# A change to a kernel

A Trainium2 kernel in raw Bass. Each change is traced through the code before it is run; then its result is given, and at the end why.

## The inputs

The reference program's inputs, by name, type and shape:

~~~text
x: float32 [8, 112, 512]
ctx_2048: float32 [8, 375, 512]
itok_BxS_0_1023: int32 [8, 112]
L0_attn_q1_w: float32 [512, 512]
L0_attn_k1_w: float32 [512, 512]
L0_attn_q2_w: float32 [512, 512]
L0_attn_k2_w: float32 [512, 512]
L0_attn_v_w: float32 [512, 512]
L0_attn_o_w: float32 [512, 512]
L0_attn_lambda_param: float32 [16]
L0_xattn_W_kvc: float32 [512, 128]
L0_xattn_W_dq: float32 [512, 192]
L0_xattn_W_uq: float32 [192, 2048]
L0_xattn_W_qr: float32 [192, 1024]
L0_xattn_W_uk: float32 [128, 2048]
L0_xattn_W_kr: float32 [128, 64]
L0_xattn_W_uv: float32 [128, 2048]
L0_xattn_W_o: float32 [2048, 512]
L0_ffn_w_gate: float32 [1408, 512]
L0_ffn_w_up: float32 [1408, 512]
L0_ffn_w_down: float32 [512, 1408]
L0_ffn_up_reorder_index: int32 [512]
L0_ffn_down_reorder_index: int32 [1408]
~~~

## The kernel

This version passes the check below. Parts that the changes do not touch are left out, as marked.

~~~python
from contextlib import ExitStack
import numpy as np
import concourse.bass as bass
from concourse import mybir
ALU = mybir.AluOpType
ACT = mybir.ActivationFunctionType
F32 = mybir.dt.float32
BF16 = mybir.dt.bfloat16
I32 = mybir.dt.int32
U32 = mybir.dt.uint32
AX = mybir.AxisListType
P = 128
B, T, D = 8, 112, 512
DC = D // P
NH, HD = 16, 32
HG = 4
NJ = NH // HG
NPROJ = 5
LK = 375
KTILES, KROWS = 3, 125
KVC, QC, ROPE, XHD = 128, 192, 64, 128
# ... lines 22 to 29 left out
F = 1408
FC = F // P
FCH = [(0, 512), (512, 512), (1024, 384)]
# ... lines 33 to 38 left out
        self.eng, self.sem, self.base, self.n = eng, sem, 0, 0
# ... lines 40 to 61 left out
class Pieces:
# ... lines 63 to 66 left out
        self.pieces = [piece for unit in self.units for piece in unit]
# ... lines 68 to 78 left out
    def first(self, u):
        return sum(len(unit) for unit in self.units[:u])
# ... lines 81 to 87 left out
    def load(self, pool, u, order, a):
        if u >= 2:
            pool.wait_ge(self.scaled, self.first(u - 1))
# ... lines 91 to 95 left out
        else:
            pool.dma_start(raw[:], a["w_down"][u - FC]).then_inc(landed, 16)
    def inverse(self, dve, p):
        u, m, at, width = self.pieces[p]
        if u >= FC and m > 0:
            return
        if m == 0:
            dve.wait_ge(self.raw_in[u % 2], self.landed(u))
        src = self.raw[u % 2][:, at:at + width] if u < FC else self.raw[u % 2][:]
        wsc, inv = self.wsc[self.slot(p)], self.inv[self.slot(p)]
        self.chain(dve.tensor_reduce(self.amax[:], src, AX.X, ALU.max, apply_absolute_value=True))
        self.chain(dve.tensor_scalar(wsc[:], self.per_max[:], self.amax[:], None, ALU.mult))
        dve.reciprocal(inv[:], wsc[:]).then_inc(self.inv_set, 1)
    def scale(self, act, p):
        u, m, at, width = self.pieces[p]
        act.wait_ge(self.inv_set, self.inverses(p))
        if p > 0:
            act.wait_ge(self.quant, p)
        src, inv = self.raw[u % 2][:, at:at + width], self.inv[self.slot(p)]
        act.activation(self.mag[:, 0:width], src, ACT.Copy, scale=inv[:, 1:2])
        act.activation(self.summ[:, 0:width], src, ACT.Copy, scale=inv[:, 0:1]).then_inc(self.scaled, 1)
# ... lines 117 to 133 left out
def build(nc, a, out):
# ... lines 135 to 137 left out
    with top:
        def sem(name):
            return top.enter_context(nc.semaphore(name))
# ... lines 141 to 174 left out
        rows_rot = sem("rows_rot")
        pool_chain = sem("pool_chain")
        count = Chain(nc.gpsimd, pool_chain)
        def gather_keys(pool, b):
            half = b % 2
            for t in range(NT):
                pool.indirect_dma_start(rows_kv[half][:, t, :], None, table[:],
                                        bass.IndirectOffsetOnAxis(row_idx[:, b * NT + t:b * NT + t + 1], 0))\
                    .then_inc(rows_in[half], 16)
        def rotate_keys(pool, b):
            half = b % 2
            pool.wait_ge(rows_in[half], 16 * NT * (b // 2 + 1))
            if b > 0:
                pool.wait_ge(rows_rot, b)
            k = rows_kv[half][:, :, KVC:KW].rearrange("p t (s r) -> p t s r", s=2)
            pool.tensor_tensor(turned[:, :, 0, :], k[:, :, 1, :], sin_q[:, :, 0, :], ALU.mult)
            count(pool.tensor_tensor(turned[:, :, 1, :], k[:, :, 0, :], sin_q[:, :, 1, :], ALU.mult))
            count(pool.tensor_tensor(k, k, cos_q[:], ALU.mult))
            pool.tensor_tensor(k, k, turned[:], ALU.add).then_inc(rows_rot, 1)
# ... lines 194 to 205 left out
        def normalise_x(dve, before, step, done=None):
# ... lines 207 to 209 left out
            for b in bs:
                last = dve.tensor_scalar(x_all[:, b, :], x_all[:, b, :], mv[:, b, 0:1], rstd[:, b:b + 1],
                                         ALU.subtract, ALU.mult)
                if done is not None:
                    last.then_inc(done, 1)
            if done is None:
                chain(last)
        w_in = keep("w_in", [P, NPROJ * DC * D])
        wqk = w_in[:, 0:4 * DC * D].rearrange("p (j m c n) -> p j m c n", j=NJ, m=4, c=DC)
        w_v = w_in[:, 4 * DC * D:NPROJ * DC * D].rearrange("p (c n) -> p c n", c=DC)
        wvo = w_in[:, 0:4 * DC * D].rearrange("p (h n) -> p h n", h=NH)
        early = w_in[:, 4 * DC * D:NPROJ * DC * D]
        wuv_t = early.rearrange("p (h n) -> p h n", h=NH)
        with ExitStack() as st:
# ... lines 224 to 227 left out
            V, PAIRS = NPROJ - 1, B // 2
            PER_PAIR = 2 * NJ
            STEPS = PAIRS * PER_PAIR
            SETS = STEPS // 2
            LAST_P = 2 * SETS - 3
            ctx_t = [rows_kv[k][:].rearrange("p t n -> p (t n)")[:, 0:DC * LK].rearrange("p (c n) -> p c n", c=DC)
                     for k in range(2)]
            down_flat = down_w[:].bitcast(F32).rearrange("p c n -> p (c n)")
            wuk_t = down_flat[:, 0:NH * KVC].rearrange("p (h n) -> p h n", h=NH)
            UQ_FIRST = 12
            x_flat = x_full[:].rearrange("p b d -> p (b d)")
            wuq_lo = x_flat[:, 0:UQ_FIRST * QC]
            spare = x_flat[:, UQ_FIRST * QC:]
            wkvc_t, wkr = spare[:, 0:D], spare[:, D:D + ROPE]
            seg_k, seg_f, row_base = (spare[:, 2 * D + k * B * NT:2 * D + (k + 1) * B * NT] for k in range(3))
            seg_k = seg_k.bitcast(I32)
            seg_i = spare[0:T, 3 * D:3 * D + B * NG].bitcast(I32)
            wuq_hi = down_flat[:, NH * KVC:NH * KVC + (NH - UQ_FIRST) * QC]
            order = sb("order", [P, FC], I32)
            per_max = sb("per_max", [P, 2])
            wkvx = sb("wkvx", [P, DC, KW])
# ... lines 249 to 254 left out
            w_out = sb("w_out", [P, DC, D])
            x_t = [sb(f"x_t{k}", [P, DC, 2 * T]) for k in range(2)]
            qk = [sb(f"qk{k}", [P, 4, 2, T]) for k in range(2)]
            v = [sb(f"v{k}", [T, D]) for k in range(2)]
# ... lines 259 to 261 left out
            o_t = [sb(f"o_t{k}", [P, NJ, T]) for k in range(4)]
            lam = sb("lam", [T, NJ, HG])
# ... lines 264 to 266 left out
            pieces = Pieces(sb, sem, chain, ident, identb, per_max)
# ... lines 268 to 273 left out
            drain_dve = sem("ab_drain_dve")
            join_in = sem("join_in")
# ... lines 276 to 282 stand in the diff
            xt_in = [sem(f"xt_in{k}") for k in range(2)]
            ctx_in = [sem(f"ctx_in{k}") for k in range(2)]
            pads_set = sem("ab_pads_set")
# ... lines 286 to 289 left out
            wo_in = [sem(f"wo_in{j}") for j in range(NJ)]
# ... lines 291 to 300 left out
            def of(s):
                pair, i = divmod(s, PER_PAIR)
                return 2 * pair + i % 2, i // 2
            def in_front(s):
                pair, i = divmod(s, PER_PAIR)
                if i < 2:
# ... lines 307 to 321 stand in the diff
            def put(name, at, letter):
                nonlocal drained_by
                place[name, at] = len(drained_by)
                drained_by += letter
# ... lines 326 to 351 stand in the diff
                return drained_by[n], drained_by[:n + 1].count(drained_by[n])
            def ring_bank(name, *at):
                return ring[:, place[name, at] % 2, :]
# ... lines 355 to 361 stand in the diff
                for t_, n_ in ((ident, "ident"), (identb, "identb"), (per_max, "per_max"), (off_mask, "off_mask"),
                               (rope_k, "rope_k"), (row_c, "row_c")):
# ... lines 364 to 378 stand in the diff
                sp.dma_start(cos_q[:], a["cos_q"]).then_inc(cs_in, 16)
                sp.dma_start(sin_q[:], a["sin_q"]).then_inc(cs_in, 16)
                sp.dma_start(wdq[:], a["w_dq"]).then_inc(xwq_in, 16)
                def store_keys(b):
                    half = b % 2
                    sp.wait_ge(keys_rot, b + 1)
                    sp.dma_start(table_rows[b, 0:LK].rearrange("(k p) n -> p k n", k=KTILES),
                                 key_rows[half][:]).then_inc(table_out[half], 16)
                def store_mean(b):
                    if b == B - 1:
                        sp.wait_ge(drain_act, drains_until(place["M", ()])[1])
# ... lines 390 to 392 left out
                def load_context(b):
                    sp.wait_ge(fill, filled("K", b - 2, 1))
# ... lines 395 to 409 stand in the diff
                    if i == PER_PAIR - 2 and 0 < pair + 1 < PAIRS - 1:
                        sp.wait_ge(fill, filled("P", s - 1))
                        sp.dma_start(x_t[pair % 2][:], a["x_t"][pair + 2]).then_inc(xt_in[pair % 2], 16)
                    if pair == PAIRS - 1 and i % 2 == 0:
# ... lines 414 to 416 left out
                    if s == STEPS - 6:
# ... lines 418 to 424 left out
            def _(pool):
                pool.dma_start(order[:], a["order"]).then_inc(ord_in, 16)
                pool.memset(mean_row[:], 0.0).then_inc(pads_set, 1)
                pool.memset(ones[:], 1.0).then_inc(pads_set, 1)
                pool.wait_ge(ord_in, 16)
                for u in range(2):
                    pieces.load(pool, u, order, a)
                def rotate(b):
                    who, value = drains_until(place["K", (b, 1)])
                    pool.wait_ge(drain_act, value)
                    if b > 0:
                        pool.wait_ge(keys_rot, b)
                    k = key_rows[b % 2][:, :, KVC:KW].rearrange("p t (s r) -> p t s r", s=2)
                    pool.tensor_tensor(rot[:, :, 0, :], k[:, :, 1, :], rope_k[:, :, 1, 0, :], ALU.mult)
                    count(pool.tensor_tensor(rot[:, :, 1, :], k[:, :, 0, :], rope_k[:, :, 1, 1, :], ALU.mult))
                    count(pool.tensor_tensor(k, k, rope_k[:, :, 0], ALU.mult))
                    pool.tensor_tensor(k, k, rot, ALU.add).then_inc(keys_rot, 1)
# ... lines 442 to 453 stand in the diff
                for half in range(2):
# ... lines 455 to 463 stand in the diff
                def bank(name, *at):
                    n = place[name, at]
# ... lines 466 to 472 left out
                def project(s):
                    n, e = divmod(s + 2, 2)
# ... lines 475 to 482 stand in the diff
                            mm = pe.matmul(r[:, i * 2 * T:(i + 1) * 2 * T], wqk[:, j, 2 * e + i, c, :],
                                           x_t[pair % 2][:, c, :], start=(c == 0), stop=(c == DC - 1))
                    mm.then_inc(fill, 1)
                def project_values(b):
# ... lines 487 to 489 left out
                    for c in range(DC):
                        mm = pe.matmul(r[0:T, :], x_t[b // 2 % 2][:, c, b % 2 * T:(b % 2 + 1) * T], w_v[:, c, :],
                                       start=(c == 0), stop=(c == DC - 1))
                    mm.then_inc(fill, 1)
                def scores(s):
                    n, e = divmod(s, 2)
# ... lines 496 to 522 left out
                def join_heads(b):
                    pair, e = divmod(b, 2)
                    pe.wait_ge(o_out, PER_PAIR * (pair + 1) - 1 + e)
                    r = bank("J", b)
                    for j in range(NJ):
                        mm = pe.matmul(r[0:T, :], o_t[b % 4][:, j, :], w_out[:, j, :],
                                       start=(j == 0), stop=(j == NJ - 1))
                    mm.then_inc(fill, 1)
                def keys(b, part):
                    half = b % 2
                    r = bank("K", b, part)
                    if part == 0:
                        pe.wait_ge(ctx_in[half], 16 * (b // 2 + 1))
                        if b == 0:
                            stored("W")
                            pe.wait_ge(wkvc_in, 16)
                    for i, k in enumerate((0, 1) if part == 0 else (2,)):
                        for c in range(DC):
                            mm = pe.matmul(r[0:KROWS, i * KW:(i + 1) * KW], ctx_t[half][:, c, k * KROWS:(k + 1) * KROWS],
                                           wkvx[:, c, :], start=(c == 0), stop=(c == DC - 1))
                    if part == 0 and b > 0:
                        mm = sum_keys(b - 1, r)
                    mm.then_inc(fill, 1)
                def sum_keys(b, r):
                    if b == 0:
                        pe.wait_ge(pads_set, 2)
                    stored("K", b, 1)
# ... lines 550 to 553 left out
                def piece(p):
                    pieces.transpose(pe, p, bank("G", p)).then_inc(fill, 1)
                def join_queries(k):
# ... lines 557 to 559 left out
                    for h in range(2):
                        head = 2 * k + h
                        w, at = (wuq_lo, head * QC) if head < UQ_FIRST else (wuq_hi, (head - UQ_FIRST) * QC)
                        for n, first in ((h, at), (2 + h, at + P - h * ROPE)):
                            mm = pe.matmul(r[:, n * P:(n + 1) * P], w[:, first:first + P], wuk_t[:, head, :],
                                           start=True, stop=True)
                    mm.then_inc(fill, 1)
                def join_values(h):
                    if h == 0:
                        pe.wait_ge(wuv_in, 16)
                    if h % 4 == 0:
                        pe.wait_ge(wo_in[h // 4], 16)
                    pe.matmul(bank("O", h), wuv_t[:, h, :], wvo[:, h, :], start=True, stop=True).then_inc(fill, 1)
# ... lines 573 to 575 left out
                for c in range(DC):
                    mm = pe.matmul(r[:, c * ROPE:(c + 1) * ROPE], wkvc_t[:, c * P:(c + 1) * P], wkr,
                                   start=True, stop=True)
# ... lines 579 to 586 stand in the diff
                    if front is not None:
                        kind, at = front
                        if kind == "V":
                            project_values(*at)
                        elif kind == "J":
                            if at[0] == 0:
                                pe.wait_ge(w_out_in, 16)
                            join_heads(*at)
                        elif kind == "K":
                            keys(*at)
                        else:
                            sum_keys(B - 1, bank("M")).then_inc(fill, 1)
                    if s > 0:
# ... lines 600 to 619 stand in the diff
                def drain(name, *at):
                    act.wait_ge(fill, filled(name, *at))
                    return ring_bank(name, *at)
                def store_chunks(s):
                    n, e = divmod(s + 2, 2)
                    r = drain("P", s)
                    for i in range(2):
                        ins = act.activation(qk[n % 2][:, 2 * e + i],
                                             r[:, i * 2 * T:(i + 1) * 2 * T].rearrange("p (b t) -> p b t", b=2),
                                             ACT.Copy, scale=1.0 if i else HD ** -0.5)
# ... lines 630 to 632 left out
                def store_keys(b, part):
                    half = b % 2
                    r = drain("K", b, part)
                    if part == 0:
                        if b >= 2:
                            act.wait_ge(table_out[half], 16 * (b // 2))
                        if b > 0:
                            store_mean(b - 1, r).then_inc(mean_out, 1)
                        tiles = slice(0, 2)
                    else:
                        tiles = slice(2, 3)
                    n = (tiles.stop - tiles.start) * KW
                    act.activation(key_rows[half][:, tiles, :], r[0:KROWS, 0:n].rearrange("p (k n) -> p k n", n=KW),
                                   ACT.Copy).then_inc(drain_act, 1)
                def store_mean(b, r):
                    if b > 0:
                        act.wait_ge(mean_stored, 16 * b)
                    return act.activation(mean_row[:, 0:KVC], r[0:1, 2 * KW:2 * KW + KVC], ACT.Copy, scale=1.0 / LK)
# ... lines 651 to 659 left out
                def store_att(s):
                    act.wait_ge(att_turn, s + 1)
                    if s > 0:
                        act.wait_ge(pv_mm, s)
                    act.activation(att_t[:], att_ps[:, 0:HG * T].rearrange("p (r t) -> p r t", r=HG),
                                   ACT.Copy).then_inc(att_out, 1)
# ... lines 666 to 669 left out
                def store_piece(p):
                    u, m, at, width = pieces.pieces[p]
                    r = drain("G", p)
                    src = r.bitcast(BF16)[:, 0:width].rearrange("p (h n) -> p h n", n=P)
                    chunk = u if u < FC else u - FC
                    cols = slice(chunk * P, (chunk + 1) * P)
                    if u < FC:
# ... lines 677 to 681 left out
                    if u < FC or m == 0:
# ... lines 683 to 691 left out
                def store_product(h):
                    act.activation(wvo[:, h, :], drain("O", h), ACT.Copy).then_inc(drain_act, 1)
                store_chunks(-2)
# ... lines 695 to 705 stand in the diff
                    if front is not None and front[0] == "V":
                        store_values(*front[1])
                    elif front is not None and front[0] == "K":
                        store_keys(*front[1])
                    elif front is not None and front[0] == "M":
# ... lines 711 to 734 stand in the diff
                def top(s):
                    dve.wait_ge(score_mm, s + 1)
# ... lines 737 to 749 left out
                def add_y(b):
                    dve.wait_ge(fill, filled("J", b))
                    x_b = x_all[:, b, :]
                    chain(dve.tensor_tensor(x_b, x_b, ring_bank("J", b)[0:T, :], ALU.add))
                    dve.nop().then_inc(drain_dve, 1)
                    chain(dve.bn_stats(stats[:, b, :], x_b))
                def round_piece(p):
                    if p >= 2:
                        dve.wait_ge(fill, filled("G", p - 2))
                    pieces.round(dve, p)
                def rows_to_gather():
                    chain(dve.tensor_copy(seg_f, seg_k))
                    chain(dve.tensor_scalar(seg_f, seg_f, row_c[:, 0:1], 0.0, ALU.add, ALU.max))
                    chain(dve.tensor_scalar(seg_f, seg_f, float(LK - 1), row_c[:, 1:2], ALU.min, ALU.mult))
                    chain(dve.tensor_tensor(row_idx[:], seg_f, row_base, ALU.add))
# ... lines 765 to 793 stand in the diff
                return st.enter_context(nc.sbuf_tensor(name, shape, dt))
            def ps(name, shape, dt=F32):
                return st.enter_context(nc.psum_tensor(name, shape, dt))
            NCH = len(FCH)
            HT_CHUNKS = ((0, 6), (6, FC))
            LAST_CHUNKS = tuple((at // P, (at + n) // P) for at, n in FCH)
            LAST = B - 1
            hid, ysum = early[0:T, 0:F], early[0:T, F:F + D]
            wqr = sb("wqr", [P, NH // 4, 3, P])
            q_n = sb("q_n", [P, NG, NH, GQ])
            q_r = sb("q_r", [P, NT, NH, GQ])
            k_n = sb("k_n", [P, NG * GK])
            k_r = sb("k_r", [P, NT, 2, GK])
            xb_t = sb("xb_t", [P, DC, T])
# ... lines 808 to 812 left out
            oc_t = sb("oc_t", [P, NH, NG, GQ])
            windowed = sb("windowed", [T, B * NG])
            mask_rows = mask[:].rearrange("t g k -> t (g k)")
            xy, xmag = mask_rows[:, 0:D], mask_rows[:, D:2 * D]
            xq = sb("xq", [T, D], BF16)
            xq_t = sb("xq_t", [P, DC, T], BF16)
# ... lines 819 to 827 left out
            hq_t = sb("hq_t", [P, FC, T], BF16)
# ... lines 829 to 833 left out
            pads_set = sem("pads_set")
# ... lines 835 to 852 left out
            def parts(b):
                keys, ahead, ffn = b + 1 < B, b + 2 < B, b > 0
                if b < 0:
                    return (("XT", "A"), ("QC", "A"), ("QR", "DD"), ("QN", "AAAA"), ("KT", "AAA"),
                            ("XT1", "A"), ("QC1", "A"), ("QR1", "DD"), ("QN1", "AAAA"))
# ... lines 858 to 865 stand in the diff
                for name_, letters_ in parts(turn_):
                    place[turn_, name_] = len(drained_by)
# ... lines 868 to 883 left out
            def _(pool):
                def hidden(f):
                    if f == LAST:
                        for n, (at, width) in enumerate(FCH[:-1]):
                            pool.wait_ge(gu_set, 2 * NCH * f + 2 * n + 2)
# ... lines 889 to 891 left out
                        return
                    pool.wait_ge(silu_out, f + 1)
# ... lines 894 to 901 stand in the diff
                        gather_keys(pool, b + 2)
                    if b > 0:
                        hidden(b - 1)
                    if b + 2 < B:
                        rotate_keys(pool, b + 2)
            @block.tensor
            def _(pe):
                drains = {"A": drain_act, "D": drain_dve}
# ... lines 910 to 918 left out
                def turn_x(b, name, batch):
                    r = bank(b, name)
                    for c in range(DC):
                        mm = pe.transpose(r[:, c * T:(c + 1) * T], x_all[:, batch, c * P:(c + 1) * P], ident[0:T, 0:T])
                    mm.then_inc(fill, 1)
                def make_qc(b, name, xt):
                    r = bank(b, name)
                    stored(b, xt)
                    for j in range(2):
                        for c in range(DC):
                            mm = pe.matmul(r[:, j * T:(j + 1) * T], wdq[:, c, j * P:(j + 1) * P], xb_t[:, c, :],
                                           start=(c == 0), stop=(c == DC - 1))
# ... lines 931 to 947 left out
                def turn_keys(b, batch):
# ... lines 949 to 956 left out
                    for t in range(NT):
                        for part in (slice(0, GK), slice(GK, P)):
                            mm = pe.matmul(r[part, t * GK:(t + 1) * GK], rows[part, t, KVC:KW], ident[part, part],
# ... lines 960 to 993 left out
                def join_heads(b):
                    r = bank(b, "Y")
                    stored(b, "PV", 3)
                    for h in range(NH):
                        mm = pe.matmul(r[0:T, :], oc_t[:, h].rearrange("p g q -> p (g q)"), wvo[:, h, :], start=(h == 0), stop=(h == NH - 1))
                    mm.then_inc(fill, 1)
                def turn_rounded_x(b):
                    r = bank(b, "XQ")
                    pe.wait_ge(xq_set, b)
                    for c in range(DC):
# ... lines 1004 to 1006 left out
                def gate_up(b, n):
                    at, width = FCH[n]
                    if n == 0:
                        stored(b, "XQ")
                    for m, w in enumerate((gate_w, up_w)):
                        r = bank(b, f"G{n}", m)
                        for c in range(DC):
                            mm = pe.matmul(r[0:T, 0:width], xq_t[:, c, :], w[:, c, at:at + width],
                                           start=(c == 0), stop=(c == DC - 1))
                        mm.then_inc(fill, 1)
                def turn_hidden(b, k, first, end, name="HT"):
                    r = bank(b, name, k)
                    for c in range(first, end):
                        at = (c - first) * P
                        mm = pe.transpose(r.bitcast(BF16)[:, at:at + T], hq[:, c * P:(c + 1) * P], identb[0:T, 0:T])
                    mm.then_inc(fill, 1)
                def down(b, chunks, name="DN", turned="HT"):
                    r = bank(b, name)
                    for k, (first, end) in enumerate(chunks):
                        stored(b, turned, k)
                        for c in range(first, end):
                            mm = pe.matmul(r[0:T, :], hq_t[:, c, :], down_w[:, c, :], start=(c == 0),
                                           stop=(c == FC - 1))
                    mm.then_inc(fill, 1)
                turn_x(-1, "XT", 0)
                make_qc(-1, "QC", "XT")
                pe.wait_ge(wqr_in, 16)
                make_queries(-1, "QN", "QR", "QC")
                turn_keys(-1, 0)
                turn_x(-1, "XT1", 1)
                pe.wait_ge(pads_set, 2)
                scores(-1, 0, (-1, "QR"))
                make_qc(-1, "QC1", "XT1")
                make_queries(-1, "QN1", "QR1", "QC1")
                for b in range(B + 1):
                    if b < B:
# ... lines 1043 to 1045 left out
                        if b > 1:
                            pe.wait_ge(hq_set, b - 1)
                            for k, (first, end) in enumerate(HT_CHUNKS):
                                turn_hidden(b, k, first, end)
# ... lines 1050 to 1067 stand in the diff
                        make_queries(b, "QN", "QR", "QC")
                    if b == B:
                        for k, (first, end) in enumerate(LAST_CHUNKS):
                            pe.wait_ge(hq_set, LAST + k + 1)
                            turn_hidden(b, k, first, end)
                        down(b, LAST_CHUNKS)
                    elif b == LAST:
                        pe.wait_ge(hq_set, LAST)
                        for k, (first, end) in enumerate(HT_CHUNKS):
                            turn_hidden(b, k, first, end, "HT1")
                        down(b, HT_CHUNKS, "DN1", "HT1")
            @block.scalar
            def _(act):
                def store(b, name, k, dst, rows=P, width=512, scale=1.0, **kw):
# ... lines 1082 to 1084 left out
                    elif kw:
                        src = src.rearrange("p (u v) -> p u v", **kw)
                    act.wait_ge(fill, filled(b, name, k))
                    act.activation(dst, src, ACT.Copy, scale=scale).then_inc(drain_act, 1)
                def store_x(b, name):
                    store(b, name, 0, xb_t[:], width=DC * T, u=DC)
                def store_qc(b, name):
                    store(b, name, 0, qc_t[:], width=2 * T, scale=(XHD + ROPE) ** -0.5, u=2)
# ... lines 1093 to 1096 left out
                def store_keys(b):
                    for k in range(2):
                        store(b, "KT", k, k_n[:, k * 512:(k + 1) * 512])
                    act.wait_ge(fill, filled(b, "KT", 2))
                    for u in range(2):
                        rows = slice(u * ROPE, (u + 1) * ROPE)
                        ins = act.activation(k_r[rows, :, u, :], ring_bank(b, "KT", 2)[rows, :]
                                             .rearrange("p (t k) -> p t k", t=NT), ACT.Copy)
                    ins.then_inc(drain_act, 1)
# ... lines 1106 to 1119 left out
                def scale_x(b):
                    act.wait_ge(xinv_set, b + 1)
                    act.activation(xmag, x_all[:, b, :], ACT.Copy, scale=xs[:, 3:4])
                    act.activation(xy, x_all[:, b, :], ACT.Copy, scale=xs[:, 2:3]).then_inc(x_scaled, 1)
                def store_rounded_x(b):
                    act.wait_ge(fill, filled(b, "XQ"))
                    src = ring_bank(b, "XQ").bitcast(BF16)[:, 0:DC * P].rearrange("p (c t) -> p c t", c=DC)
                    act.activation(xq_t[:], src[:, :, 0:T], ACT.Copy).then_inc(drain_act, 1)
                def silu(f):
                    act.wait_ge(gu_set, 2 * NCH * (f + 1))
                    act.activation(hid, hid, ACT.Silu).then_inc(silu_out, 1)
                def scale_hidden(f):
                    act.wait_ge(hinv_set, f + 1)
                    act.activation(up[:], hid, ACT.Copy, scale=hs[f % 2][:, 3:4])
                    act.activation(hid, hid, ACT.Copy, scale=hs[f % 2][:, 2:3]).then_inc(h_scaled, 1)
                def silu_part(n):
                    at, width = FCH[n]
                    act.wait_ge(gu_set, 2 * NCH * LAST + 2 * n + 1)
                    act.activation(hid[:, at:at + width], hid[:, at:at + width], ACT.Silu).then_inc(silu_out, 1)
                def scale_hidden_part(n):
# ... lines 1140 to 1143 left out
                    act.activation(up[:, at:at + width], hid[:, at:at + width], ACT.Copy, scale=s[:, 3:4])
                    act.activation(hid[:, at:at + width], hid[:, at:at + width], ACT.Copy,
                                   scale=s[:, 2:3]).then_inc(h_scaled, 1)
                def store_hidden(b, chunks, name="HT"):
                    for k, (first, end) in enumerate(chunks):
                        act.wait_ge(fill, filled(b, name, k))
                        src = ring_bank(b, name, k).bitcast(BF16)[:, 0:(end - first) * P]
                        act.activation(hq_t[:, first:end, :], src.rearrange("p (c t) -> p c t", c=end - first)[:, :, 0:T],
                                       ACT.Copy).then_inc(drain_act, 1)
                store_x(-1, "XT")
                store_qc(-1, "QC")
                store_queries(-1, "QN")
                store_keys(-1)
                store_x(-1, "XT1")
# ... lines 1158 to 1160 left out
                for b in range(B):
                    store_probs(b)
                    if b + 1 < B:
                        store_keys(b)
                    if b > 1:
                        store_hidden(b, HT_CHUNKS)
# ... lines 1167 to 1176 stand in the diff
                    if b > 0:
                        silu(b - 1)
                        scale_hidden(b - 1)
                    if b + 2 < B:
                        store_queries(b, "QN", (0,))
                    deviation(b)
                    if b + 2 < B:
                        store_queries(b, "QN", (1, 2, 3))
# ... lines 1185 to 1188 left out
                for n in range(NCH):
                    silu_part(n)
                for n in range(NCH):
# ... lines 1192 to 1195 left out
            def _(dve):
# ... lines 1197 to 1225 left out
                def gate_up_products(b, n):
                    f = b - 1
                    at, width = FCH[n]
                    for m, (dst, s) in enumerate(((hid, gate_s), (up, up_s))):
                        dve.wait_ge(fill, filled(b, f"G{n}", m))
                        ins = dve.scalar_tensor_tensor(dst[:, at:at + width], ring_bank(b, f"G{n}", m)[0:T, 0:width],
                                                       xq_s[:, f:f + 1], s[:, at:at + width], ALU.mult, ALU.mult)
                        chain(ins)
                        dve.nop().then_inc(gu_set, 1)
                        dve.nop().then_inc(drain_dve, 1)
                def hidden_scale(f):
                    s, at = hs[f % 2], FCH[-1][0]
                    if f == LAST:
                        dve.wait_ge(silu_out, f + NCH)
# ... lines 1240 to 1263 left out
                def add_y(b):
                    dve.wait_ge(fill, filled(b, "Y"))
                    x = x_all[:, b, :]
                    chain(dve.tensor_tensor(x, x, ring_bank(b, "Y")[0:T, :], ALU.add))
                    dve.nop().then_inc(drain_dve, 1)
                    chain(dve.bn_stats(stats_b[:], x))
# ... lines 1270 to 1299 left out
                def round_x(b):
                    dve.wait_ge(x_scaled, b + 1)
                    if b > 0:
                        dve.wait_ge(fill, filled(b, "XQ"))
# ... lines 1304 to 1311 left out
                rotary_queries(-1, "QR")
                shift(0)
                window(1)
                normalise(0)
                rotary_queries(-1, "QR1")
# ... lines 1317 to 1329 stand in the diff
                        window(b + 2)
                    if b > 0:
# ... lines 1332 to 1334 left out
                    add_y(b)
                    variances(True, b > 1)
                    if b + 2 < B:
                        rotary_queries(b, "QR")
# ... lines 1339 to 1349 left out
                for n in range(NCH):
                    gate_up_products(B, n)
# ... lines 1352 to 1354 left out
                for n in range(NCH):
# ... lines 1356 to 1366 left out
def kernel(x, ctx_2048, itok_BxS_0_1023, L0_attn_q1_w, L0_attn_k1_w, L0_attn_q2_w, L0_attn_k2_w, L0_attn_v_w,
# ... lines 1368 to 1379 left out
    lam = np.asarray(L0_attn_lambda_param).reshape(1, NJ, HG)
# ... lines 1381 to 1390 left out
    seg_rows = np.tile(groups.transpose(2, 0, 1).reshape(GQ, B * NG), (NH, 1))
# ... lines 1392 to 1429 left out
~~~

## The check

Each version is built for the chip and then run in the instruction-level simulator with its race detector on. The run must end, and the outputs must be finite and agree with the reference within bounds. A version can fail by a data race, a semaphore race, a deadlock, NaN or inf, wrong values, a read of memory that it has not written, or a refusal by the build. The simulator fills memory that was never written with NaN and refuses most reads of bytes that still belong to an earlier tile.

## Change 1, to the kernel above

~~~diff
--- before.py
+++ after.py
@@ -276,7 +276,8 @@
             wkvc_in = sem("wkvc_in")
             ord_in = sem("ord_in")
             lam_in = sem("lam_in")
-            wj_in = [sem(f"wj_in{j}") for j in range(NJ)]
+            w0_in = [sem(f"w0_in{e}") for e in range(2)]
+            wj_in = [sem(f"wj_in{j}") for j in range(1, NJ)]
             wv_in = sem("wv_in")
             w_out_in = sem("w_out_in")
             wuq_in = sem("wuq_in")
@@ -307,15 +308,24 @@
                     return "V", (2 * pair + i,)
                 if pair > 0 and i < 4:
                     return "J", (2 * pair - 4 + i,)
-                k = i - 2 if pair == 0 else 4 * pair + i - 2
-                if k < 2 * B:
+                if pair < PAIRS - 1:
+                    k = i - 2 if pair == 0 else 5 * pair + i - 3 + (i >= BEHIND[pair])
                     return "K", (k // 2, k % 2)
-                return ("M", ()) if k == 2 * B else None
-            def piece_at(s):
-                return s + 2
+                return ("M", ()) if i == 4 else None
+            BEHIND = {1: 6, 2: 5}
+            def keys_behind(s):
+                pair, i = divmod(s, PER_PAIR)
+                if i + 1 != BEHIND.get(pair):
+                    return ()
+                k = 5 * pair + i - 2
+                return ((k // 2, k % 2),)
+            def last_keys(s):
+                front = in_front(s)
+                parts = [front[1]] if front is not None and front[0] == "K" else []
+                return [b for b, part in [*parts, *keys_behind(s)] if part == 1]
             def joined_at(s):
-                return range(s - 2, s - 1) if 2 <= s < 2 + NH // 2 else range(0)
-            VALUES_AT = {28: (0, 2), 29: (2, 4), 30: (4, 8), 31: (8, 12)}
+                return range(2 * s - 6, 2 * s - 4) if 3 <= s < 3 + NH // 4 else range(0)
+            VALUES_AT = {27: (0, 1), 28: (1, 4), 29: (4, 6), 30: (6, 10), 31: (10, 13)}
             def values_at(s):
                 return range(*VALUES_AT.get(s, (0, 0)))
             place, drained_by = {}, ""
@@ -326,26 +336,32 @@
             put("P", (-2,), "A")
             put("W", (), "A")
             put("P", (-1,), "A")
-            for p in (0, 1):
-                put("G", (p,), "A")
             for s in range(STEPS):
                 front = in_front(s)
                 if front is not None:
                     put(*front, "D" if front[0] == "J" else "A")
                 if s <= LAST_P:
                     put("P", (s,), "A")
-                put("G", (piece_at(s),), "A")
+                else:
+                    for h in values_at(s):
+                        put("O", (h,), "A")
+                for at in keys_behind(s):
+                    put("K", at, "A")
+                put("G", (s,), "A")
                 for k in joined_at(s):
                     put("Q", (k,), "A")
-                for h in values_at(s):
-                    put("O", (h,), "A")
-            for h in (12, 13):
-                put("O", (h,), "A")
-            put("J", (B - 2,), "D")
+                if s <= LAST_P:
+                    for h in values_at(s):
+                        put("O", (h,), "A")
+                elif s == STEPS - 1:
+                    put("J", (B - 2,), "D")
+            put("G", (STEPS,), "A")
+            put("O", (13,), "A")
             put("O", (14,), "A")
             put("J", (B - 1,), "D")
+            put("G", (STEPS + 1,), "A")
             put("O", (15,), "A")
-            assert piece_at(STEPS - 1) + 1 == len(pieces.pieces)
+            assert STEPS + 2 == len(pieces.pieces)
             def filled(name, *at):
                 return place[name, at] + 1
             def drains_until(n):
@@ -355,7 +371,8 @@
             @block.sync
             def _(sp):
                 sp.dma_start(x_t[0][:], a["x_t"][0]).then_inc(xt_in[0], 16)
-                sp.dma_start(wqk[:, 0], a["w_qk"][0]).then_inc(wj_in[0], 16)
+                for e in range(2):
+                    sp.dma_start(wqk[:, 0, 2 * e:2 * e + 2], a["w_qk"][0][:, 2 * e:2 * e + 2]).then_inc(w0_in[e], 16)
                 for t_, n_ in ((wkvc_t, "w_kvc_t"), (wkr, "w_kr")):
                     sp.dma_start(t_, a[n_]).then_inc(join_in, 16)
                 sp.dma_start(lam[:], a["lam"]).then_inc(lam_in, 16)
@@ -364,15 +381,15 @@
                     sp.dma_start(t_[:], a[n_]).then_inc(consts_in, 16)
                 for t_, n_ in ((row_base, "row_base"), (seg_i, "seg_rows"), (seg_k, "seg_keys")):
                     sp.dma_start(t_, a[n_]).then_inc(consts_in, 16)
-                sp.dma_start(wqk[:, 1], a["w_qk"][1]).then_inc(wj_in[1], 16)
+                sp.dma_start(wqk[:, 1], a["w_qk"][1]).then_inc(wj_in[0], 16)
                 sp.dma_start(w_v, a["w_v"]).then_inc(wv_in, 16)
                 sp.dma_start(wkvx[:, :, 0:KVC], a["w_kvc"]).then_inc(wkvc_in, 16)
                 sp.dma_start(ctx_t[0], a["ctx_t"][0]).then_inc(ctx_in[0], 16)
-                sp.dma_start(wqk[:, 2], a["w_qk"][2]).then_inc(wj_in[2], 16)
+                sp.dma_start(wqk[:, 2], a["w_qk"][2]).then_inc(wj_in[1], 16)
                 sp.dma_start(wuk_t, a["w_uk_t"]).then_inc(wuq_in, 16)
                 sp.dma_start(wuq_lo, a["w_uq_t"][:, 0:UQ_FIRST * QC]).then_inc(wuq_in, 16)
                 sp.dma_start(wuq_hi, a["w_uq_t"][:, UQ_FIRST * QC:NH * QC]).then_inc(wuq_in, 16)
-                sp.dma_start(wqk[:, 3], a["w_qk"][3]).then_inc(wj_in[3], 16)
+                sp.dma_start(wqk[:, 3], a["w_qk"][3]).then_inc(wj_in[2], 16)
                 sp.dma_start(ctx_t[1], a["ctx_t"][1]).then_inc(ctx_in[1], 16)
                 sp.dma_start(x_t[1][:], a["x_t"][1]).then_inc(xt_in[1], 16)
                 sp.dma_start(w_out[:], a["w_attn_o"]).then_inc(w_out_in, 16)
@@ -395,15 +412,13 @@
                     sp.dma_start(ctx_t[b % 2], a["ctx_t"][b]).then_inc(ctx_in[b % 2], 16)
                 for s in range(STEPS):
                     pair, i = divmod(s, PER_PAIR)
-                    front = in_front(s)
-                    if front is not None and front[0] == "K" and front[1][1] == 1:
-                        b = front[1][0]
+                    for b in last_keys(s):
                         if b + 2 < B:
                             load_context(b + 2)
                         if b > 0:
                             store_mean(b - 1)
                         store_keys(b)
-                    if s == 2 + NH // 2:
+                    if s == 3 + NH // 4:
                         sp.wait_ge(fill, filled("Q", NH // 2 - 1))
                         sp.wait_ge(idx_set, 1)
                         sp.dma_start(x_all, a["x"].rearrange("b t d -> t b d")).then_inc(x_in, 16)
@@ -442,12 +457,11 @@
                 pool.wait_ge(consts_in, 16 * 9)
                 u = 2
                 for s in range(STEPS):
-                    if u < FC + DC and pieces.first(u - 1) - 1 <= piece_at(s):
+                    if u < FC + DC and pieces.first(u - 1) - 1 <= s:
                         pieces.load(pool, u, order, a)
                         u += 1
-                    front = in_front(s)
-                    if front is not None and front[0] == "K" and front[1][1] == 1:
-                        rotate(front[1][0])
+                    for b in last_keys(s):
+                        rotate(b)
                 assert u == FC + DC
                 pool.wait_ge(cs_in, 32)
                 pool.wait_ge(idx_set, 1)
@@ -455,9 +469,7 @@
                     pool.wait_ge(table_out[half], 8 * B)
                 pool.wait_ge(mean_stored, 16 * B)
                 pool.wait_ge(fill, filled("K", B - 1, 1))
-                for b in range(2):
-                    gather_keys(pool, b)
-                    rotate_keys(pool, b)
+                gather_keys(pool, 0)
             @block.tensor
             def _(pe):
                 drains = {"A": drain_act, "D": drain_dve}
@@ -475,8 +487,10 @@
                     pair, j = divmod(n, NJ)
                     if j == 0 and e == 0:
                         pe.wait_ge(xt_in[pair % 2], 16 * (pair // 2 + 1))
-                    if pair == 0 and e == 0:
-                        pe.wait_ge(wj_in[j], 16)
+                    if n == 0:
+                        pe.wait_ge(w0_in[e], 16)
+                    elif pair == 0 and e == 0:
+                        pe.wait_ge(wj_in[j - 1], 16)
                     r = bank("P", s)
                     for i in range(2):
                         for c in range(DC):
@@ -579,8 +593,6 @@
                 mm.then_inc(fill, 1)
                 project(-1)
                 pe.wait_ge(consts_in, 16 * 9)
-                for p in (0, 1):
-                    piece(p)
                 for s in range(STEPS):
                     scores(s)
                     front = in_front(s)
@@ -600,20 +612,28 @@
                         turn(s - 1)
                     if s <= LAST_P:
                         project(s)
+                    else:
+                        for h in values_at(s):
+                            join_values(h)
+                    for at in keys_behind(s):
+                        keys(*at)
                     if s > 0:
                         heads_out(s - 1)
-                    piece(piece_at(s))
+                    piece(s)
                     for k in joined_at(s):
                         join_queries(k)
-                    for h in values_at(s):
-                        join_values(h)
+                    if s <= LAST_P:
+                        for h in values_at(s):
+                            join_values(h)
+                    elif s == STEPS - 1:
+                        join_heads(B - 2)
+                piece(STEPS)
                 turn(STEPS - 1)
-                for h in (12, 13):
-                    join_values(h)
+                join_values(13)
+                join_values(14)
                 heads_out(STEPS - 1)
-                join_heads(B - 2)
-                join_values(14)
                 join_heads(B - 1)
+                piece(STEPS + 1)
                 join_values(15)
             @block.scalar
             def _(act):
@@ -695,11 +715,7 @@
                 act.activation(wkvx[:, :, KVC:KW], drain("W")[:, 0:DC * ROPE].rearrange("p (c n) -> p c n", c=DC),
                                ACT.Copy).then_inc(drain_act, 1)
                 store_chunks(-1)
-                for p in (0, 1):
-                    pieces.scale(act, p)
-                for p in (0, 1):
-                    store_piece(p)
-                pieces.scale(act, 2)
+                pieces.scale(act, 0)
                 for s in range(STEPS):
                     exp(s)
                     front = in_front(s)
@@ -711,24 +727,31 @@
                         store_mean(B - 1, drain("M")).then_inc(drain_act, 1)
                     if s > 0:
                         store_att(s - 1)
-                    if s + 1 < STEPS:
-                        pieces.scale(act, piece_at(s + 1))
+                    pieces.scale(act, s + 1)
                     if s <= LAST_P:
                         store_chunks(s)
+                    else:
+                        for h in values_at(s):
+                            store_product(h)
+                    for at in keys_behind(s):
+                        store_keys(*at)
                     if s > 0:
                         store_heads(s - 1)
-                    store_piece(piece_at(s))
+                    store_piece(s)
                     for k in joined_at(s):
                         store_joined(k)
-                    for h in values_at(s):
-                        store_product(h)
+                    if s <= LAST_P:
+                        for h in values_at(s):
+                            store_product(h)
+                store_piece(STEPS)
+                store_att(STEPS - 1)
                 norm_deviation(act, 0, 0)
-                store_att(STEPS - 1)
-                for h in (12, 13):
-                    store_product(h)
+                store_product(13)
+                store_product(14)
                 store_heads(STEPS - 1)
-                store_product(14)
+                pieces.scale(act, STEPS + 1)
                 norm_deviation(act, 0, 1)
+                store_piece(STEPS + 1)
                 store_product(15)
             @block.vector
             def _(dve):
@@ -765,29 +788,27 @@
                     dve.tensor_copy(seg_rows[:], seg_i).then_inc(idx_set, 1)
                 dve.wait_ge(consts_in, 16 * 9)
                 rows_to_gather()
-                for p in (0, 1):
-                    pieces.inverse(dve, p)
-                for p in (0, 1):
-                    round_piece(p)
-                pieces.inverse(dve, 2)
+                pieces.inverse(dve, 0)
                 dve.wait_ge(lam_in, 16)
                 for s in range(STEPS):
                     top(s)
-                    round_piece(piece_at(s))
+                    round_piece(s)
                     front = in_front(s)
                     if front is not None and front[0] == "J":
                         if front[1][0] == 0:
                             dve.wait_ge(x_in, 16)
                         add_y(*front[1])
-                    if s + 1 < STEPS:
-                        pieces.inverse(dve, piece_at(s + 1))
+                    pieces.inverse(dve, s + 1)
                     combine(s)
+                round_piece(STEPS)
                 norm_variance(dve, 0)
+                pieces.inverse(dve, STEPS + 1)
+                add_y(B - 2)
                 normalise_x(dve, 0, 0)
-                add_y(B - 2)
                 add_y(B - 1)
                 norm_variance(dve, 1)
                 normalise_x(dve, 0, 1)
+                round_piece(STEPS + 1)
         xq_s = keep("xq_s", [T, B])
         with ExitStack() as st:
             def sb(name, shape, dt=F32):
@@ -858,8 +879,7 @@
                 if b == B:
                     return (("XQ", "A"), ("G0", "DD"), ("G1", "DD"), ("G2", "DD"), ("HT", "AAA"), ("DN", "D"))
                 return (("PT", "AA"), ("KT", "AAA" * keys), ("HT", "AA" * (b > 1)), ("PV", "AAAA"), ("DN", "D" * (b > 1)),
-                        ("XQ", "A" * ffn), ("G0", "DD" * ffn), ("XT", "A" * ahead), ("QC", "A" * ahead),
-                        ("G1", "DD" * ffn), ("G2", "DD" * ffn), ("Y", "D"), ("QR", "DD" * ahead), ("QN", "AAAA" * ahead),
+                        ("XT", "A" * ahead), ("XQ", "A" * ffn), ("QC", "A" * ahead), ("G0", "DD" * ffn), ("G1", "DD" * ffn), ("G2", "DD" * ffn), ("Y", "D"), ("QR", "DD" * ahead), ("QN", "AAAA" * ahead),
                         ("HT1", "AA" * (b == LAST)), ("DN1", "D" * (b == LAST)))
             place, drained_by = {}, ""
             for turn_ in range(-1, B + 1):
@@ -894,8 +914,12 @@
                     for at, end in ((0, FCH[-1][0]), (FCH[-1][0], F)):
                         pool.tensor_tensor(hid[:, at:end], hid[:, at:end], up[:, at:end],
                                            ALU.mult).then_inc(hid_set, 1)
+                gather_keys(pool, 1)
                 pool.memset(k_r[ROPE:P, :, 0, :], 0.0).then_inc(pads_set, 1)
                 pool.memset(k_r[0:ROPE, :, 1, :], 0.0).then_inc(pads_set, 1)
+                pool.wait_ge(pads_set, 2)
+                rotate_keys(pool, 0)
+                rotate_keys(pool, 1)
                 for b in range(B + 1):
                     if b + 2 < B:
                         pool.wait_ge(fill, filled(b, "PV", 3))
@@ -1050,18 +1074,17 @@
                         attend(b)
                         if b > 1:
                             down(b, HT_CHUNKS)
+                    if b + 2 < B:
+                        turn_x(b, "XT", b + 2)
                     if b > 0:
                         turn_rounded_x(b)
-                        gate_up(b, 0)
-                    if b + 2 < B:
-                        turn_x(b, "XT", b + 2)
                     if b + 1 < B:
                         scores(b, b + 1, (b - 1, "QR" if b else "QR1"))
                     if b + 2 < B:
                         make_qc(b, "QC", "XT")
                     if b > 0:
-                        gate_up(b, 1)
-                        gate_up(b, 2)
+                        for n in range(NCH):
+                            gate_up(b, n)
                     if b < B:
                         join_heads(b)
                     if b + 2 < B:
@@ -1167,10 +1190,11 @@
                     if b > 0:
                         scale_x(b - 1)
                     store_outputs(b)
+                    if b + 2 < B:
+                        store_x(b, "XT")
                     if b > 0:
                         store_rounded_x(b)
                     if b + 2 < B:
-                        store_x(b, "XT")
                         store_qc(b, "QC")
                     if b + 1 < B:
                         exp(b + 1)
@@ -1317,13 +1341,11 @@
                 for b in range(B):
                     if b > 1:
                         add_down(b, b - 2)
-                    if b > 0:
-                        gate_up_products(b, 0)
                     if b + 1 < B:
                         shift(b + 1)
                     if b > 0:
-                        gate_up_products(b, 1)
-                        gate_up_products(b, 2)
+                        for n in range(NCH):
+                            gate_up_products(b, n)
                     if b + 1 < B:
                         normalise(b + 1)
                     if b + 2 < B:
~~~

### Trace

1. Hunks in order.
 - `w0_in` (two semaphores) replaces `wj_in[0]`; `wj_in` now covers j=1..3.
 - `in_front`, `BEHIND`, `keys_behind`, `last_keys`, `joined_at` and `VALUES_AT` reschedule K, M, Q and O.
 - The `put` list is reordered: G is no longer two pieces ahead, and the tail changes.
 - SP: `wqk[:, 0]` loads in two halves; `last_keys` drives the stores; `x_all` loads at s=7.
 - Pool: raw loads and `rotate` follow the new steps; only `gather_keys(pool, 0)` stays in block one.
 - PE, ACT and DVE: the loops and tails follow the new schedule.
 - Block two: XT moves before XQ and G0 after QC; both rotations come after the pads.

2. Constants: PAIRS=4, PER_PAIR=8, STEPS=32, SETS=16, LAST_P=29. Does every K part occur once, in order? Pair 0, i=2..7, gives k=0..5. Pair 1 gives 6, 7 at i=4,5, then 9, 10 at i=6,7. `keys_behind(13)` gives 5+5-2=8. Pair 2: i=4 gives 11, behind it 10+4-2=12, then 13, 14, 15. All of 0..15 appear once, ascending. M is at s=28. Both parts behind are part 0, (4,0) and (6,0), so `last_keys` returns one b per completing step. `BEHIND` is assigned before the first call of `in_front`.

3. Does the PE fill in `put` order? Loop: front, P(s) or late O, behind K, G(s), Q, early O, with J(6) at s=31. PE has `project`/`join_values`, `keys`, `piece(s)`, `join_queries`, `join_values` or `join_heads(B - 2)`. Tail: G32, O13, O14, J7, G33, O15 on both sides. ACT drains the A entries in that order: G32, O13, O14, G33, O15. DVE drains J6 then J7. O counts: 0; 1-3; 4,5; 6-9; 10-12; then 13, 14, 15, which makes sixteen. Q: s=3..6 gives 0..7. The orders match.

4. Weight halves. `project(-2)` gives n=0, e=0 and reads m=0,1; `project(-1)` gives e=1 and reads m=2,3. Those are `2 * e:2 * e + 2`, each behind `pe.wait_ge(w0_in[e], 16)`. For j=1..3 the wait is `wj_in[j - 1]`, and SP increments indices 0, 1, 2 for weights 1, 2, 3. Each semaphore has one DMA, so the full 16 means landed. The host array's rank is not printed, but its former source slot likely matched `[P, 4, DC, 128]`.

5. K behind, at s=13. Can `keys(4, 0)` read a context not loaded? `load_context(4)` is issued at s=7 after fill of K(2,1), and PE waits `ctx_in[0]` for 48. `sum_keys(3, r)` waits for K(3,1) to be stored. ACT drained that as this step's front, before P13 and K(4,0). ACT needs `table_out[0] >= 32`, from batches 0 and 2 (s=3, s=7), and `mean_stored >= 48`. SP's `store_mean(2)` needs fill K(3,1) and the mean written at K(3,0), s=12. Neither waits on K(4,0). At s=20, K(6,0) needs context 6 (issued at s=14), table batch 4 (s=14) and mean 4, which SP reaches after fill K(5,1). No cycle.

6. Pieces: 11 units of 2 and 4 of 3 make 34, as the assertion requires. ACT scales 0 in the prelude, s+1 in step s, and 33 in the tail. DVE inverts s+1 after rounding s. `scale(s+1)` waits `quant >= s+1`, which `round_piece(s)` gives. Pool loads unit 2 at s=1 (scaled 2), a middle unit 8 at s=13 (first(7)=14), and unit 14 at s=27 (first(13)=28). Piece 31, the first of unit 14, is inverted at s=30. `scaled >= first(u - 1)` shows unit u-2 fully consumed. Round, inverse, scale and store keep their former relative order, so slot reuse in the loop is unchanged.

7. Is `x_all` at s=7 too early? It overlays `wuq_lo`, `wkvc_t`, `wkr` and the segment constants. SP waits `filled("Q", 7)`, filled at s=6 and after W. `idx_set` ends `rows_to_gather`, whose last instruction reads `seg_i` behind the chained ones. The x load is thus behind every printed reader. `wuk_t` and `wuq_hi` sit in `down_w`, written from piece 22 on, after Q7.

8. Value products. `wvo` block j covers 2048 floats, exactly `wqk[:, j]`. The last projections of j=0..3 in pair 3 are s=23, 25, 27, 29. O0 at s=27 needs block 0 and `wuv_in`; the SP branch is s=26. O4 (s=29), O8 (s=30) and O12 (s=31) each wait `wo_in[h // 4]`. The reload waits themselves are left out; their even steps 24, 26, 28, 30 can be served by projections PE has issued by then, without those products. Nothing printed makes a cycle.

9. Tail, searching for a deadlock. J6 at s=31 waits `o_out >= 31`; ACT gives `store_heads(30)` in step 31 after O12. G32 reuses O12's bank. O13 needs J6 drained: DVE reaches `add_y(6)` after round 32, variance 0 and an inverse that returns at once (piece 33 has m=2). `normalise_x(dve, 0, 0)` may need ACT's `norm_deviation(act, 0, 0)`. ACT reaches that after `store_piece(32)` and `store_att(31)`, both fed by PE ahead of O13. J7 needs O13 drained and `o_out` 32; ACT gets there after O14. `norm_deviation(act, 0, 1)` needs `add_y(7)`; before it ACT only has `scale(33)`, needing quant 33 from round 32. Round 33 then releases G33, whose bank was O14's, and O15 uses J7's. This closes.

10. Does putting `add_y(B - 2)` between variance 0 and normalise 0 corrupt statistics? It writes `stats[:, 6, :]` and batch 6. The earlier variance 0 preceded this add too, so its batches exclude 6; the chain wait orders the add before its `bn_stats`. The bodies of the norm functions are left out.

11. Block two ring. PE: PV, DN, XT, XQ, QC, G0-G2, Y. ACT: PV, XT, XQ, QC. DVE: DN, G0-G2, Y. `parts` agrees. At b=2, XT's bank waits HT1, XQ's waits PV0, QC's waits PV1, and the banks of G0's two halves wait PV2 and PV3. DVE now runs `shift(b + 1)` before G0; PE issues those scores before QC and G0, so shift never waits behind a product. ACT drains QC before `exp(b + 1)`. At b=7, where XT, QC and scores vanish, XQ follows DN, and b=8 keeps its entries. `xb_t` is overwritten only after fill XT(b), behind QC(b-1) on PE, whose matmuls complete in program order as the Trainium skill's TensorE page says.

12. Gathers. Gather 0 is issued in block one after table, mean and K(7,1) waits. Its wait is `rows_in[0]` in `rotate_keys(pool, 0)`. Gather 1 writes `rows_kv[1]`, which lasts through both blocks; the context readers are behind the K(7,1) wait. Rotation 1 waits `rows_in[1]` and `rows_rot >= 1`, which orders reuse of `turned`. Gather 2 into half 0 waits PV3 of turn 0. PE's guard inside `turn_keys` is in left-out lines; a wait on `rows_rot` by batch is required for later batches, whose rotations already ran in this block. The allocation of `turned` is left out, too.

13. Weighing: no fault is found. The riskiest new access is K(4,0)/K(6,0) behind P, closed by `stored("K", b, 1)` and the `table_out` wait. Next is PE's read of rows rotated in block two, which rests on an unseen guard. The forecast is a pass, with that guard and the aliasing of `turned` as residual risks.

Verdict before the run: it passes the check (chance of passing: 83 in 100).

### Result

The version passed the check. It also gave the right result on a Trainium2 chip.

## Why change 1 passed

A near version failed with a data race:

~~~text
RaceCondition: Serialization hazard (Pool instruction with Q7 core 4 writing SBUF partitions 64-79 then Pool instruction with Q7 core 0 writing SBUF partitions 64-79): the earlier instruction is Pool instruction #78 and engine Pool is only synchronized with Pool instructions through #77 when the current instruction issues; two Q7 cores both reading, or both writing, the same 16 SBUF partitions at the same time can corrupt data and hang the Pool engine (seen on trn2 hardware). Make the Pool engine wait for the earlier instruction's completion before it issues the current one.
Earlier instruction:
[cut]
~~~

From that version to this one:

~~~diff
--- before.py
+++ after.py
@@ -915,8 +915,9 @@
                         pool.tensor_tensor(hid[:, at:end], hid[:, at:end], up[:, at:end],
                                            ALU.mult).then_inc(hid_set, 1)
-                rotate_keys(pool, 0)
+                gather_keys(pool, 1)
                 pool.memset(k_r[ROPE:P, :, 0, :], 0.0).then_inc(pads_set, 1)
                 pool.memset(k_r[0:ROPE, :, 1, :], 0.0).then_inc(pads_set, 1)
-                gather_keys(pool, 1)
+                pool.wait_ge(pads_set, 2)
+                rotate_keys(pool, 0)
                 rotate_keys(pool, 1)
                 for b in range(B + 1):
~~~

The easiest place to break is the start of the Pool stream in block two. `pool.memset(k_r[ROPE:P, :, 0, :], 0.0)` starts at partition 64. With cores counted from the operand's start, core 0 writes partitions 64-79. The instructions in `rotate_keys` cover rows from partition 0, so there core 4 writes 64-79. Pool program order does not hold the cores back from each other, as the Trainium skill's GPSIMD page says. The message adds the deciding rule: two cores must not both write the same 16 partitions without a wait.

The near version ran `rotate_keys(pool, 0)` directly before that memset. Instruction #78 is likely its last add, `pool.tensor_tensor(k, k, turned[:], ALU.add).then_inc(rows_rot, 1)`, which nothing awaited before the memset. The message reports synchronization only through #77.

Here the memsets come first. The two cover 64-127 and 0-63, so they share no partition. `pool.wait_ge(pads_set, 2)` then completes both before the first multiply of `rotate_keys(pool, 0)`. Before the memsets, the block-one Pool rotations are complete: `pool.wait_ge(table_out[half], 8 * B)` follows stores that themselves waited on `keys_rot`. `gather_keys(pool, 1)` in between issues indirect DMAs, and this version passed without a wait between them and the memsets. A version with the new order but without the `pads_set` wait was not run.

The trace in hindsight. The pass was reached without the deciding check. Step 12 treats the gathers and rotations but never mentions the Q7 core map, the memset starting at partition 64, or `pool.wait_ge(pads_set, 2)`. Step 13 therefore ranks other accesses as riskiest.

Step 9 is false in "G32 reuses O12's bank". The order is O12, G31, J6, G32 and the ring has two slots, so G32 reuses G31's bank and J6 reuses O12's. The no-cycle conclusion survives.

The run settles, for this version, the doubts on left-out lines: the reload waits (step 8), the norm bodies (step 10), and the guard in `turn_keys` and the place of `turned` (step 12). Step 6 rests on the left-out split into units, though 34 agrees with the assertion.

To carry over. When a Pool instruction whose operand starts at another partition is moved beside full-height Pool work, map cores from each operand's start and check that a completion wait stands between any two that put different cores on the same 16 partitions.
